# A change to a kernel

A Trainium2 kernel in raw Bass. Each change is traced through the code before it is run; then its result is given, and at the end why.

## The inputs

The reference program's inputs, by name, type and shape:

~~~text
L0_attn_x: float32 [32, 256, 128]
L0_attn_Wq: float32 [512, 128]
L0_attn_Wk: float32 [512, 128]
L0_attn_Wv: float32 [1024, 128]
L0_ffn_w1_w: float32 [512, 128]
L0_ffn_w1_s: float32 [512]
L0_ffn_w2_w: float32 [512, 128]
L0_ffn_w2_s: float32 [512]
L0_ffn_h1_w: float32 [512, 512]
L0_ffn_h1_s: float32 [512]
L0_ffn_h2_w: float32 [512, 512]
L0_ffn_h2_s: float32 [512]
L0_ffn_w3_w: float32 [128, 512]
L0_ffn_w3_s: float32 [128]
~~~

## The kernel

This version passes the check below. Parts that the changes do not touch are left out, as marked.

~~~python
from contextlib import ExitStack
import concourse.bass as bass
from concourse import mybir
F32 = mybir.dt.float32
F32R = mybir.dt.float32r
I32 = mybir.dt.int32
ACT = mybir.ActivationFunctionType
ALU = mybir.AluOpType
AX = mybir.AxisListType
P = 128
D = 128
HID = 512
KC = HID // P
EPS = 1e-5
LEAD = 3
LAG = 2
RING = 4
AT1_SLOT = 2
NORM1_SLOT = 3
X1T_SLOT = 4
L1_SLOTS = (5, 6, 7, 8)
L2_SLOT = 9
AT0_SLOT = 10
STATS1_SLOT = 14
L3_SLOT = 12
XT_SLOT = 14
L4_SLOT = 14
YT_SLOT = 15
NORM2_SLOT = 9
def count(i, per, more):
    reg, off = i
    fixed = off * per + more
    return fixed if reg is None else reg * per + fixed
def plus(i, n):
    return i[0], i[1] + n
def is_first(i):
    return i[0] is None and i[1] == 0
def need(eng, sem, value):
    if not isinstance(value, int) or value > 0:
        eng.wait_ge(sem, value)
def layer_kernel(nc, x, wq, wk, wv, w1_w, w1_s, w2_w, w2_s, h1_w, h1_s, h2_w, h2_s, w3_w, w3_s, out):
    B, N, _ = x.shape
    H = wv.shape[0] // D
    R = wq.shape[0] // H
    PAIRS = B // 2
    TOK = 2 * N
    TT = TOK // P
    NT = N // P
    J = 2 * H
    VT = TT * H * D // TOK
    V_ORDER = [(0, 0), (1, 0), (0, 1), (1, 1), (2, 0), (3, 0), (2, 1), (3, 1)]
    V_OF_UNIT = {0: 2, H // 2: 4, H: 6, H + H // 2: 8}
    x_rows = x.rearrange("(i b) (t p) d -> i p (b t) d", b=2, p=P)
    out_rows = out.rearrange("(i b) (t p) d -> i p (b t) d", b=2, p=P)
    def exists(i):
        return i[0] is not None or i[1] < PAIRS
    def row(i):
        return i[1] if i[0] is None else i[0] + i[1]
    with ExitStack() as ctx:
        def sb(name, shape, dt=F32, at=None):
            return (at or ctx).enter_context(nc.sbuf_tensor(name, shape, dt))
        def sem(name):
            return ctx.enter_context(nc.semaphore(name))
        ident = sb("ident", [P, P])
        minus_half = sb("minus_half", [P, TT])
        NSC = 4 * KC + 2
        scales = sb("scales", [P, NSC])
        half_s1 = sb("half_s1", [P, KC])
        half_s12 = sb("half_s12", [P, KC])
        a_hi, a_lo = (sb(f"a_{s}", [P, H, D], F32R) for s in ("hi", "lo"))
        wv_hi, wv_lo = (sb(f"wv_{s}", [P, H * D], F32R) for s in ("hi", "lo"))
        w1_hi, w1_lo = (sb(f"w1_{s}", [P, HID], F32R) for s in ("hi", "lo"))
        w2_hi, w2_lo = (sb(f"w2_{s}", [P, HID], F32R) for s in ("hi", "lo"))
        h1_hi, h1_lo = (sb(f"h1_{s}", [P, KC, HID], F32R) for s in ("hi", "lo"))
        h2_hi, h2_lo = (sb(f"h2_{s}", [P, KC, HID], F32R) for s in ("hi", "lo"))
        w3_hi, w3_lo = (sb(f"w3_{s}", [P, KC, D], F32R) for s in ("hi", "lo"))
# ... lines 77 to 80 left out
        v_hi, v_lo = (sb(f"v_{s}", [P, TT, H * D], F32R) for s in ("hi", "lo"))
        t_hi, t_lo = (sb(f"t_{s}", [P, H, TOK], F32R) for s in ("hi", "lo"))
        prob = sb("prob", [P, RING, NT, N])
        pt_hi, pt_lo = (sb(f"pt_{s}", [P, RING, NT, N], F32R) for s in ("hi", "lo"))
# ... lines 85 to 89 left out
        xt_hi, xt_lo = ([sb(f"xt_{s}{n}", [P, TOK], F32R) for n in range(2)] for s in ("hi", "lo"))
        x1 = sb("x1", [P, TT, D])
        y = sb("y", [P, TT, D])
        stats1, stats2 = (sb(f"stats{n}", [P, TT, 6]) for n in (1, 2))
        var_eps1, var_eps2 = (sb(f"var_eps{n}", [P, TT]) for n in (1, 2))
        mv1, mv2 = (sb(f"mv{n}", [P, TT, 2]) for n in (1, 2))
        rstd1, rstd2 = (sb(f"rstd{n}", [P, TT]) for n in (1, 2))
# ... lines 97 to 105 left out
        x1t_hi, x1t_lo = (sb(f"x1t_{s}", [P, TOK], F32R) for s in ("hi", "lo"))
        act32 = sb("act32", [P, 2, TOK])
        odd_hi, odd_lo = (sb(f"odd_{s}", [P, KC, TOK], F32R) for s in ("hi", "lo"))
        even_hi, even_lo = (sb(f"even_{s}", [P, KC, TOK], F32R) for s in ("hi", "lo"))
        turns_buf = sb("turns_buf", [P, TOK])
        at, tanh_out, yt = turns_buf[:, 0:N], turns_buf, turns_buf
        bank = [ctx.enter_context(nc.psum_tensor(f"bank{n}", [P, 512], F32)) for n in range(8)]
        ff = bank[0:2]
        pj = bank[2]
        sc = bank[3:5]
        pt = bank[5:7]
        acc = bank[7]
        AT_BANK = [pj, ff[0]]
        X1T_BANK, YT_BANK, L4_BANK, XT_BANK = ff[1], ff[1], ff[0], pj
        T_FIRST = [pt[0], pt[1], acc, pj, ff[0], ff[1], pt[0], pt[1]]
        V_FIRST = [acc, pj, ff[0], ff[1]]
        V_BANKS = [pj, pt[(L2_SLOT + 1) % 2]]
        T_BANKS = [pj, pt[(L3_SLOT + 1) % 2]]
        PREP_BANK = [sc[0], sc[1], ff[0], ff[1]]
        SCALES_BANK, FLAG_BANK = ff[0], ff[0]
# ... lines 126 to 136 left out
        s_st1, s_mv1, s_st2, s_mv2 = sem("stats1"), sem("mv1"), sem("stats2"), sem("mv2")
        s_ve1, s_rs1, s_x1 = sem("var_eps1"), sem("rstd1"), sem("x1_ready")
        s_x1t_mm, s_x1t_hi, s_x1t_lo = sem("x1t_mm"), sem("x1t_hi"), sem("x1t_lo")
        s_z1, s_z2, s_tanh, s_silu, s_gate, s_l2, s_gelu2, s_l3, s_gelu3 = (sem(n) for n in (
            "z1_mm", "z2_mm", "tanh", "silu", "gate", "l2_mm", "gelu2", "l3_mm", "gelu3"))
        s_1hi, s_1lo, s_2hi, s_2lo, s_3hi, s_3lo = (
            sem(f"l{n}_{s}") for n in (1, 2, 3) for s in ("hi", "lo"))
        s_l4, s_yt, s_yt_mm, s_yadd = sem("l4_mm"), sem("yt_ready"), sem("yt_mm"), sem("y_added")
        s_ve2, s_rs2, s_y = sem("var_eps2"), sem("rstd2"), sem("y_ready")
        block = ctx.enter_context(nc.Block())
        def steps(eng, step, between):
            step((None, 0), True, True, False, False)
            between()
            step((None, 1), True, True, True, False)
            last = (PAIRS - 3) // 2 * 2
            with eng.Fori(2, last - 1, 2) as r:
                step((r, 0), True, True, True, True)
                step((r, 1), True, True, True, True)
            for i in range(last, PAIRS + 2):
                step((None, i), i < PAIRS, i + 1 < PAIRS, i <= PAIRS, True)
        G_ATT = 4
        PREP = [(a_hi[:, 0:4, :], a_lo[:, 0:4, :]), (a_hi[:, 4:8, :], a_lo[:, 4:8, :]),
# ... lines 159 to 163 left out
        NPREP = len(PREP)
        FIRST_PREP_SLOT = 2
        def prep_of_slot(j, ffn, cur):
            g = G_ATT + j - FIRST_PREP_SLOT
            return g if cur and not ffn and G_ATT <= g < NPREP else None
        def hold(eng, s, value):
            eng.wait_ge(s, value)
            eng.sem_inc(s_held)
        def prep_bank(g, like):
            b = (PREP_BANK[g] if g < G_ATT else ff[g % 2])[:, :]
            return b.rearrange("p (c n) -> p c n", n=D) if len(like.shape) == 3 else b
        def units(i, j, cur, nxt, ahead):
            if j + ahead < J:
                return [(i, j + ahead)] if cur else []
            return [(plus(i, 1), j + ahead - J)] if nxt else []
        def fills(i, cur, nxt):
            return [(k, i, 4 + k) if k < 4 else (k, plus(i, 1), k - 4)
                    for k in range(2 * KC) if (cur if k < 4 else nxt)]
        def v_cols(n):
            t, half = V_ORDER[n]
            return t, slice(half * TOK, (half + 1) * TOK)
        def v_bank(i, n):
            return V_FIRST[n] if is_first(i) and n < len(V_FIRST) else V_BANKS[n % 2]
        def t_bank(i, h):
            return T_FIRST[h] if is_first(i) else T_BANKS[h % 2]
        def xt_of(i):
            return xt_hi[i[1] % 2], xt_lo[i[1] % 2]
        @block.sync
        def _(sp):
            sp.dma_start(x_in[:, :, :], x_rows[0]).then_inc(s_xin, 16)
            sp.dma_start(wq_in[:, :, :], wq.rearrange("(h r) d -> r h d", h=H)).then_inc(s_wqk, 16)
            sp.dma_start(wk_in[:, :, :], wk.rearrange("(h r) d -> r h d", h=H)).then_inc(s_wqk, 16)
            sp.dma_start(wv_in[:, :, :], wv.rearrange("(h p) d -> p h d", h=H)).then_inc(s_wv, 16)
            for n, s in enumerate((w1_s, w2_s, h1_s, h2_s)):
                sp.dma_start(scales_in[n * KC:(n + 1) * KC, :], s.rearrange("(c p) -> c p", p=P)).then_inc(s_wf, 16)
            for n in (4 * KC, 4 * KC + 1):
                sp.dma_start(scales_in[n:n + 1, :], w3_s.rearrange("(a p) -> a p", a=1)).then_inc(s_wf, 16)
            sp.dma_start(w1_in[:, :, :], w1_w.rearrange("(c p) d -> p c d", p=P)).then_inc(s_wf, 16)
            sp.dma_start(w2_in[:, :, :], w2_w.rearrange("(c p) d -> p c d", p=P)).then_inc(s_wf, 16)
            sp.dma_start(h1_in[:, :, :], h1_w.rearrange("(c p) d -> p c d", p=P)).then_inc(s_wf, 16)
            sp.dma_start(h2_in[:, :, :], h2_w.rearrange("(c p) d -> p c d", p=P)).then_inc(s_wf, 16)
            sp.dma_start(w3_in[:, :], w3_w).then_inc(s_wf, 16)
            sp.dma_start(res[:, :, :], x_rows[0]).then_inc(s_res, 16)
            for i in (1, 2):
                sp.wait_ge(s_xt_mm, i)
                sp.dma_start(x_in[:, :, :], x_rows[i]).then_inc(s_xin, 16)
            def step(i, cur, nxt, ffn, tail):
                if ffn and cur:
                    sp.wait_ge(s_x1, count(i, 1, 0))
                    sp.dma_start(res[:, :, :], x_rows[row(i)]).then_inc(s_res, 16)
                if tail:
                    sp.wait_ge(s_y, count(i, 1, -1))
                    sp.dma_start(out_rows[row(plus(i, -2))], y[:, :, :]).then_inc(s_yfree, 16)
                if exists(plus(i, 3)):
                    sp.wait_ge(s_xt_mm, count(i, 1, 3))
                    sp.dma_start(x_in[:, :, :], x_rows[row(plus(i, 3))]).then_inc(s_xin, 16)
            steps(sp, step, lambda: None)
            sp.wait_ge(s_yfree, 16 * PAIRS)
        @block.gpsimd
        def _(pool):
            nc.gpsimd.memset(ident[:, :], 0.0).then_inc(s_zero, 1)
            nc.gpsimd.memset(minus_half[:, :], -0.5).then_inc(s_zero, 1)
            pool.wait_ge(s_zero, 1)
            nc.gpsimd.affine_select(out=ident[:, :], in_=ident[:, :], compare_op=ALU.not_equal, fill=1.0,
                                    base=0, pattern=[[-1, P]], channel_multiplier=1).then_inc(s_ident, 1)
            def norm(i, j):
                pool.wait_ge(s_inv, count(i, J, j + 1))
                nc.gpsimd.tensor_tensor(prob[:, j % RING, :, :], prob[:, j % RING, :, :],
                                        inv_total[:, j % RING, :].unsqueeze(2).to_broadcast([P, NT, N]),
                                        ALU.mult).then_inc(s_norm, 1)
            def lo_part(f, c, hi, lo, s_in, s_lo):
                pool.wait_ge(s_in, count(f, KC, c + 1))
                nc.gpsimd.tensor_tensor(lo[:, c, :], act32[:, c % 2, :], hi[:, c, :].bitcast(F32),
                                        ALU.subtract).then_inc(s_lo, 1)
            def rstd(f, mv, var_eps, out_rstd, s_mv, s_ve, s_rs):
                hold(pool, s_mv, count(f, TT, TT))
                nc.gpsimd.tensor_scalar(var_eps[:, :], mv[:, :, 1], EPS, None, ALU.add).then_inc(s_ve, 1)
                pool.wait_ge(s_ve, count(f, 1, 1))
                nc.gpsimd.tensor_tensor(out_rstd[:, :], var_eps[:, :], minus_half[:, :], ALU.pow).then_inc(s_rs, 1)
            def norm2(g, t):
                last = nc.gpsimd.tensor_scalar(y[:, t, :], y[:, t, :], mv2[:, t, 0:1], rstd2[:, t:t + 1],
                                               ALU.subtract, ALU.mult)
                if t == TT - 1:
                    last.then_inc(s_y, 1)
            for j in range(LEAD - 1):
                norm((None, 0), j)
            def step(i, cur, nxt, ffn, tail):
                f, g = plus(i, -1), plus(i, -2)
                for j in range(J):
                    for pair, u in units(i, j, cur, nxt, LEAD - 1):
                        norm(pair, u)
                    if ffn and j in L1_SLOTS:
                        lo_part(f, j - L1_SLOTS[0], odd_hi, odd_lo, s_1hi, s_1lo)
                    if tail and j == NORM2_SLOT:
                        if ffn:
                            lo_part(f, 0, even_hi, even_lo, s_2hi, s_2lo)
                        rstd(g, mv2, var_eps2, rstd2, s_mv2, s_ve2, s_rs2)
                        hold(pool, s_rs2, count(g, 1, 1))
                        for c in range(1, KC):
                            if ffn:
                                lo_part(f, c, even_hi, even_lo, s_2hi, s_2lo)
                            if c < 3:
                                norm2(g, c - 1)
                    if tail and j in (NORM2_SLOT + 1, NORM2_SLOT + 2):
                        norm2(g, j - NORM2_SLOT + 1)
                    if not ffn:
                        continue
                    if j == AT1_SLOT:
                        rstd(f, mv1, var_eps1, rstd1, s_mv1, s_ve1, s_rs1)
                    for c in range(KC):
                        if j == L2_SLOT and not tail:
                            lo_part(f, c, even_hi, even_lo, s_2hi, s_2lo)
                        if j == L3_SLOT:
                            lo_part(f, c, odd_hi, odd_lo, s_3hi, s_3lo)
            steps(pool, step, lambda: None)
        @block.scalar
        def _(act):
            def copy(dst, src):
                return nc.scalar.activation(dst, src, ACT.Copy)
            def prep(g):
                act.wait_ge(s_prep_mm, g + 1)
                copy(PREP[g][0], prep_bank(g, PREP[g][0])).then_inc(s_prep_hi, 1)
            def xt_part(i):
                act.wait_ge(s_xt_mm, count(i, 1, 1))
                copy(xt_of(i)[0][:, :], XT_BANK[:, :]).then_inc(s_xt_hi, 1)
            def t_part(i, h):
                act.wait_ge(s_t_mm, count(i, H, h + 1))
                copy(t_hi[:, h, :], t_bank(i, h)[:, :]).then_inc(s_t_hi, 1)
            def v_part(i, n):
                t, cols = v_cols(n)
                act.wait_ge(s_v_mm, count(i, VT, n + 1))
                copy(v_hi[:, t, cols], v_bank(i, n)[:, :]).then_inc(s_v_hi, 1)
            def acc_copy(i, b):
                act.wait_ge(s_pv, count(i, J, (b + 1) * H))
                if b == 0:
                    need(act, s_silu, count(i, KC, 0))
                else:
                    need(act, s_yt_mm, count(i, 1, 0))
                copy(at, acc[:, b * N:(b + 1) * N]).then_inc(s_acc, 1)
            def exp(i, j):
                act.wait_ge(s_max, count(i, J, j + 1))
                need(act, s_pt_mm, count(i, J, j - RING + 1))
                for nt in range(NT):
                    last = nc.scalar.activation(prob[:, j % RING, nt, :], sc[j % 2][:, nt * N:(nt + 1) * N],
                                                ACT.Exp, bias=neg_max[:, j % RING, nt:nt + 1],
                                                accum_out=total[:, j % RING, nt:nt + 1])
                last.then_inc(s_exp, 1)
            def pt_part(i, j):
                act.wait_ge(s_pt_mm, count(i, J, j + 1))
                need(act, s_pv, count(i, J, j - RING + 1))
                copy(pt_hi[:, j % RING, :, :], pt[j % 2].rearrange("p (t n) -> p t n", n=N)).then_inc(s_pt_hi, 1)
            def tanh(f, c):
                act.wait_ge(s_z1, count(f, KC, c + 1))
                if c == 0:
                    act.wait_ge(s_at, count(f, 2, 2))
                else:
                    act.wait_ge(s_silu, count(f, KC, c))
                nc.scalar.activation(tanh_out[:, :], ff[0][:, :], ACT.Tanh,
                                     scale=half_s1[:, c:c + 1]).then_inc(s_tanh, 1)
            def l1_hi(f, c):
                act.wait_ge(s_gate, count(f, KC, c + 1))
                copy(odd_hi[:, c, :], act32[:, c % 2, :]).then_inc(s_1hi, 1)
            def gelu(f, c, n_scale, s_mm, s_prior_lo, n_prior, s_out):
                act.wait_ge(s_mm, count(f, KC, c + 1))
                act.wait_ge(s_prior_lo, count(f, KC, n_prior))
                nc.scalar.activation(act32[:, c % 2, :], ff[c % 2][:, :], ACT.Gelu,
                                     scale=scales[:, n_scale * KC + c:n_scale * KC + c + 1]).then_inc(s_out, 1)
            prep(0)
            prep(1)
            xt_part((None, 0))
            prep(2)
            prep(3)
# ... lines 336 to 346 left out
            xt_part((None, 1))
            act.wait_ge(s_scales_mm, 1)
            copy(scales[:, :], SCALES_BANK[:, 0:NSC]).then_inc(s_scales, 1)
            def step(i, cur, nxt, ffn, tail):
                f, i1, i2 = plus(i, -1), plus(i, 1), plus(i, 2)
                for j in range(J):
                    g = prep_of_slot(j - 1, ffn, cur)
                    if g is not None:
                        prep(g)
                    after_burst = j - 1 in (L2_SLOT, L3_SLOT)
                    if cur and not after_burst:
                        pt_part(i, j)
                    if ffn and j - 1 in L1_SLOTS:
                        l1_hi(f, j - 1 - L1_SLOTS[0])
                    if ffn and j in L1_SLOTS:
                        tanh(f, j - L1_SLOTS[0])
                    if ffn and j == LAG - 1:
                        acc_copy(f, 1)
                    if ffn and j == X1T_SLOT:
                        act.wait_ge(s_x1t_mm, count(f, 1, 1))
                        copy(x1t_hi[:, :], X1T_BANK[:, :]).then_inc(s_x1t_hi, 1)
                    for pair, u in units(i, j, cur, nxt, LEAD):
                        if j not in (L2_SLOT, L3_SLOT):
                            exp(pair, u)
                    if cur and after_burst:
                        pt_part(i, j)
                    if j == L2_SLOT:
                        tiles = fills(i, cur, nxt)
                        for c in range(KC):
                            for k, pair, n in tiles:
                                if c == 0 and k == 1:
                                    for unit in units(i, j, cur, nxt, LEAD):
                                        exp(*unit)
                                    acc_copy(i, 0)
                                if k // 2 == c:
                                    v_part(pair, n)
                            if ffn:
                                gelu(f, c, 2, s_l2, *((s_1lo, KC - 1 + c) if c < 2 else (s_2lo, c - 1)), s_gelu2)
                    if j == L3_SLOT:
                        for c in range(KC):
                            if nxt:
                                t_part(i1, 2 * c)
                            if c == 0:
                                for unit in units(i, j, cur, nxt, LEAD):
                                    exp(*unit)
                            if nxt:
                                t_part(i1, 2 * c + 1)
                            if ffn:
                                gelu(f, c, 3, s_l3, *((s_2lo, KC - 1 + c) if c < 2 else (s_3lo, c - 1)), s_gelu3)
                    if cur and exists(i2) and j == XT_SLOT:
                        xt_part(i2)
                    if ffn and j == L4_SLOT:
                        act.wait_ge(s_l4, count(f, 1, 1))
                        if cur:
                            act.wait_ge(s_at, count(i, 2, 1))
                        nc.scalar.activation(yt[:, :], L4_BANK[:, :], ACT.Copy,
                                             scale=scales[:, 4 * KC:4 * KC + 1]).then_inc(s_yt, 1)
            steps(act, step, lambda: None)
        @block.vector
        def _(dve):
            def minus(dst, src, hi):
                return nc.vector.tensor_tensor(dst, src, hi.bitcast(F32), ALU.subtract)
            def prep(g):
                hi, lo = PREP[g]
                dve.wait_ge(s_prep_hi, g + 1)
                minus(lo, prep_bank(g, lo), hi).then_inc(s_prep_lo, 1)
            def largest_lo(g):
                lo = PREP[g][1]
                dve.wait_ge(s_prep_lo, g + 1)
                nc.vector.tensor_reduce(lo_max[:, g - G_ATT:g - G_ATT + 1], lo.bitcast(F32),
                                        AX.X if len(lo.shape) == 2 else AX.XY,
                                        ALU.max, apply_absolute_value=True).then_inc(s_lomax, 1)
            def xt_part(i):
                hi, lo = xt_of(i)
                dve.wait_ge(s_xt_hi, count(i, 1, 1))
                minus(lo[:, :], XT_BANK[:, :], hi[:, :]).then_inc(s_xt_lo, 1)
            def t_part(i, h):
                dve.wait_ge(s_t_hi, count(i, H, h + 1))
                minus(t_lo[:, h, :], t_bank(i, h)[:, :], t_hi[:, h, :]).then_inc(s_t_lo, 1)
            def v_part(i, n):
                t, cols = v_cols(n)
                dve.wait_ge(s_v_hi, count(i, VT, n + 1))
                minus(v_lo[:, t, cols], v_bank(i, n)[:, :], v_hi[:, t, cols]).then_inc(s_v_lo, 1)
            def row_max(i, j):
                dve.wait_ge(s_sc, count(i, J, j + 1))
                nc.vector.tensor_reduce(neg_max[:, j % RING, :], sc[j % 2].rearrange("p (t m) -> p t m", m=N),
                                        AX.X, ALU.max, negate=True).then_inc(s_max, 1)
            def inverse(i, j):
                dve.wait_ge(s_exp, count(i, J, j + 1))
                nc.vector.reciprocal(inv_total[:, j % RING, :], total[:, j % RING, :]).then_inc(s_inv, 1)
            def res_add(i, b):
                dve.wait_ge(s_at, count(i, 2, b + 1))
                if b == 0:
                    dve.wait_ge(s_res, count(i, 16, 16))
                half = res[:, NT * b:NT * (b + 1), :]
                nc.vector.tensor_tensor(half, AT_BANK[b][:, 0:N].rearrange("p (t d) -> p t d", d=D), half,
                                        ALU.add).then_inc(s_radd, 1)
            def stats(i, src, tiles, stat, mv, s_src, n_src, s_st, s_mv):
                dve.wait_ge(s_src, n_src)
                for t in tiles:
                    nc.vector.bn_stats(stat[:, t, :], src[:, t, :]).then_inc(s_st, 1)
                for t in tiles:
                    hold(dve, s_st, count(i, TT, t + 1))
                    nc.vector.bn_aggr(mv[:, t, :], stat[:, t, :]).then_inc(s_mv, 1)
            def stats_res(i, b):
                stats(i, res, range(NT * b, NT * (b + 1)), stats1, mv1, s_radd, count(i, 2, b + 1), s_st1, s_mv1)
            def norm1(f):
                dve.wait_ge(s_rs1, count(f, 1, 1))
                need(dve, s_x1t_mm, count(f, 1, 0))
                for t in range(TT):
                    last = nc.vector.tensor_scalar(x1[:, t, :], res[:, t, :], mv1[:, t, 0:1],
                                                   rstd1[:, t:t + 1], ALU.subtract, ALU.mult)
                last.then_inc(s_x1, 1)
            def gate(f, c):
                a32 = act32[:, c % 2, :]
                dve.wait_ge(s_tanh, count(f, KC, c + 1))
                if c < 2:
                    need(dve, s_3lo, count(f, KC, c - 1))
                else:
                    dve.wait_ge(s_1lo, count(f, KC, c - 1))
                nc.vector.scalar_tensor_tensor(out=a32, in0=tanh_out[:, :], scalar=1.0,
                                               in1=ff[0][:, :], op0=ALU.add, op1=ALU.mult).then_inc(s_silu, 1)
                dve.wait_ge(s_silu, count(f, KC, c + 1))
                dve.wait_ge(s_z2, count(f, KC, c + 1))
                nc.vector.scalar_tensor_tensor(out=a32, in0=ff[1][:, :], scalar=half_s12[:, c:c + 1],
                                               in1=a32, op0=ALU.mult, op1=ALU.mult).then_inc(s_gate, 1)
            def hi_part(f, c, hi, s_in, s_hi):
                dve.wait_ge(s_in, count(f, KC, c + 1))
                nc.vector.tensor_copy(hi[:, c, :], act32[:, c % 2, :]).then_inc(s_hi, 1)
            first = (None, 0)
            prep(0)
            prep(1)
            xt_part(first)
            prep(2)
            prep(3)
# ... lines 482 to 492 left out
            xt_part((None, 1))
            dve.wait_ge(s_scales, 1)
            nc.vector.tensor_scalar(half_s1[:, :], scales[:, 0:KC], 0.5, None, ALU.mult).then_inc(s_halves, 1)
            dve.wait_ge(s_halves, 1)
            nc.vector.tensor_tensor(half_s12[:, :], half_s1[:, :], scales[:, KC:2 * KC], ALU.mult).then_inc(s_halves, 1)
            dve.wait_ge(s_halves, 2)
            def step(i, cur, nxt, ffn, tail):
                f, g, i1, i2 = (plus(i, n) for n in (-1, -2, 1, 2))
                for j in range(J):
# ... lines 502 to 513 left out
                    if cur:
                        dve.wait_ge(s_pt_hi, count(i, J, j + 1))
                        minus(pt_lo[:, j % RING, :, :], pt[j % 2].rearrange("p (t n) -> p t n", n=N),
                              pt_hi[:, j % RING, :, :]).then_inc(s_pt_lo, 1)
                    if group is not None:
                        largest_lo(group)
                    if ffn and j == X1T_SLOT:
                        dve.wait_ge(s_x1t_hi, count(f, 1, 1))
                        minus(x1t_lo[:, :], X1T_BANK[:, :], x1t_hi[:, :]).then_inc(s_x1t_lo, 1)
                    if ffn and j in L1_SLOTS:
                        gate(f, j - L1_SLOTS[0])
                    if j == L2_SLOT:
                        tiles = fills(i, cur, nxt)
                        for c in range(KC):
                            for k, pair, n in tiles:
                                if k // 2 == c:
                                    v_part(pair, n)
                            if tail and c == 0:
                                stats(g, y, range(TT), stats2, mv2, s_yadd, count(g, 1, 1), s_st2, s_mv2)
                            if ffn:
                                hi_part(f, c, even_hi, s_gelu2, s_2hi)
                    if cur and j == AT0_SLOT:
                        res_add(i, 0)
                    if j == L3_SLOT:
                        for c in range(KC):
                            if nxt:
                                t_part(i1, 2 * c)
                                t_part(i1, 2 * c + 1)
                            if ffn:
                                hi_part(f, c, odd_hi, s_gelu3, s_3hi)
                    if cur and exists(i2) and j == XT_SLOT:
                        xt_part(i2)
                    if cur and j == STATS1_SLOT:
                        stats_res(i, 0)
                    if ffn and j == YT_SLOT:
                        dve.wait_ge(s_yt_mm, count(f, 1, 1))
                        need(dve, s_yfree, count(f, 16, 0))
                        nc.vector.tensor_tensor(y[:, :, :], YT_BANK.rearrange("p (t d) -> p t d", d=D),
                                                x1[:, :, :], ALU.add).then_inc(s_yadd, 1)
            def flag():
                dve.wait_ge(s_lomax, NPREP - G_ATT)
                nc.vector.tensor_reduce(lo_max[:, 15:16], lo_max[:, 0:NPREP - G_ATT], AX.X, ALU.max).then_inc(s_lomax, 1)
                dve.wait_ge(s_flagt, 1)
                nc.vector.tensor_reduce(lo_flag[0:1, 0:1], FLAG_BANK[0:1, 0:P], AX.X, ALU.max).then_inc(s_flag, 1)
            steps(dve, step, flag)
        @block.tensor
        def _(pe):
            mm, turn = nc.tensor.matmul, nc.tensor.transpose
            any_lo = []
            def three(dst, w_hi, w_lo, m_hi, m_lo, start, stop):
                mm(dst, w_hi, m_hi, start=start, stop=False)
                mm(dst, w_hi, m_lo, start=False, stop=False)
                return mm(dst, w_lo, m_hi, start=False, stop=stop)
            def turns(dst, blocks, s_out):
                for n, b in enumerate(blocks):
                    last = turn(dst[:, n * P:(n + 1) * P], b, ident[:, :])
                last.then_inc(s_out, 1)
            def turn_x(i):
                pe.wait_ge(s_xin, count(i, 16, 16))
                turns(XT_BANK, [x_in[:, t, :] for t in range(TT)], s_xt_mm)
            def project_t(i, h):
                hi, lo = xt_of(i)
                three(t_bank(i, h)[:, :], a_hi[:, h, :], a_lo[:, h, :], hi[:, :], lo[:, :],
                      True, True).then_inc(s_t_mm, 1)
            def project_v(i, n):
                hi, lo = xt_of(i)
                t, cols = v_cols(n)
                rows = slice(t * P, (t + 1) * P)
                three(v_bank(i, n)[:, :], hi[:, rows], lo[:, rows], wv_hi[:, cols], wv_lo[:, cols],
                      True, True).then_inc(s_v_mm, 1)
            def scores(i, j):
                b, h = j // H, j % H
                hi, lo = xt_of(i)
                if j < H:
                    pe.wait_ge(s_t_lo, count(i, H, h + 1))
                need(pe, s_exp, count(i, J, j - 1))
                for nt in range(NT):
                    q = slice(b * N + nt * P, b * N + (nt + 1) * P)
                    m = slice(b * N, (b + 1) * N)
                    last = three(sc[j % 2][:, nt * N:(nt + 1) * N], t_hi[:, h, q], t_lo[:, h, q],
                                 hi[:, m], lo[:, m], True, True)
                last.then_inc(s_sc, 1)
# ... lines 596 to 608 left out
            def times_v(i, j):
# ... lines 610 to 615 left out
                for mt in range(NT):
                    v = slice(h * D, (h + 1) * D)
                    last = three(acc[:, b * N:(b + 1) * N], v_hi[:, b * NT + mt, v], v_lo[:, b * NT + mt, v],
                                 pt_hi[:, j % RING, mt, :], pt_lo[:, j % RING, mt, :],
                                 h == 0 and mt == 0, h == H - 1 and mt == NT - 1)
                last.then_inc(s_pv, 1)
            def turn_attention(i, b):
                pe.wait_ge(s_acc, count(i, 2, b + 1))
                turns(AT_BANK[b], [at[:, t * P:(t + 1) * P] for t in range(NT)], s_at)
            def layer(dst, w_hi, w_lo, m_hi, m_lo, with_lo, s_parts=None, first=0, between=None):
                n = len(w_hi)
                for c in range(n):
                    if between is not None and c == n // 2:
                        between()
                    if s_parts is not None:
                        pe.wait_ge(s_parts, first + c)
                    mm(dst, w_hi[c], m_hi[c], start=(c == 0), stop=False)
                    last = mm(dst, w_hi[c], m_lo[c], start=False, stop=(c == n - 1 and not with_lo))
                    if with_lo:
                        last = mm(dst, w_lo[c], m_hi[c], start=False, stop=(c == n - 1))
                return last
            def either(emit):
                with pe.If(any_lo[0]):
                    emit(True)
                with pe.Else():
                    emit(False)
            def layer1(f, o, with_lo):
                cols = slice(o * P, (o + 1) * P)
                if o == 0:
                    pe.wait_ge(s_x1t_lo, count(f, 1, 1))
                    pe.wait_ge(s_radd, count(f, 2, 2))
                for b, hi, lo, s_read, s_out in ((ff[0], w1_hi, w1_lo, s_silu, s_z1), (ff[1], w2_hi, w2_lo, s_gate, s_z2)):
                    if o > 0:
                        pe.wait_ge(s_read, count(f, KC, o))
                    layer(b[:, :], [hi[:, cols]], [lo[:, cols]], [x1t_hi[:, :]], [x1t_lo[:, :]],
                          with_lo).then_inc(s_out, 1)
            def layer23(f, between, w_hi, w_lo, m_hi, m_lo, prior, s_parts, s_gelu, s_out, with_lo):
                for o in range(KC):
                    cols = slice(o * P, (o + 1) * P)
                    between(2 * o)
                    if o < 2:
                        pe.wait_ge(prior[o][0], count(f, KC, prior[o][1]))
                    else:
                        pe.wait_ge(s_gelu, count(f, KC, o - 1))
                    layer(ff[o % 2][:, :], [w_hi[:, c, cols] for c in range(KC)],
                          [w_lo[:, c, cols] for c in range(KC)], [m_hi[:, c, :] for c in range(KC)],
                          [m_lo[:, c, :] for c in range(KC)], with_lo,
                          s_parts if o == 0 else None, count(f, KC, 1),
                          lambda: between(2 * o + 1)).then_inc(s_out, 1)
            def layer4(f, with_lo):
                pe.wait_ge(s_gelu3, count(f, KC, 3))
                layer(L4_BANK[:, :], [w3_hi[:, c, :] for c in range(KC)], [w3_lo[:, c, :] for c in range(KC)],
                      [odd_hi[:, c, :] for c in range(KC)], [odd_lo[:, c, :] for c in range(KC)], with_lo,
                      s_3lo, count(f, KC, 1)).then_inc(s_l4, 1)
            pe.wait_ge(s_wqk, 32)
            for g in range(2):
                for h in range(4):
                    last = mm(PREP_BANK[g][:, h * D:(h + 1) * D], wq_in[:, 4 * g + h, :], wk_in[:, 4 * g + h, :],
                              start=True, stop=True)
                last.then_inc(s_prep_mm, 1)
            first = (None, 0)
            pe.wait_ge(s_ident, 1)
# ... lines 678 to 704 left out
            def step(i, cur, nxt, ffn, tail):
                f, i1, i2 = plus(i, -1), plus(i, 1), plus(i, 2)
                for j in range(J):
# ... lines 708 to 732 left out
                    if j == L2_SLOT:
                        def values(place):
                            for k, pair, n in fills(i, cur, nxt):
                                if k == place:
                                    if k == 0 and nxt:
                                        pe.wait_ge(s_xt_lo, count(i1, 1, 1))
                                    elif k == 0:
                                        pe.wait_ge(s_t_lo, count(i, H, H - 1))
                                    elif k == 1:
                                        pe.wait_ge(s_pt_lo, count(i, J, j))
                                    else:
                                        pe.wait_ge(s_v_lo, count(i, VT, k + 3))
                                    project_v(pair, n)
                        if ffn:
                            either(lambda w: layer23(f, values, h1_hi, h1_lo, odd_hi, odd_lo, ((s_silu, KC), (s_gate, KC)),
                                                     s_1lo, s_gelu2, s_l2, w))
                        else:
                            for k in range(2 * KC):
                                values(k)
                    if cur and j == AT0_SLOT:
                        pe.wait_ge(s_v_lo, count(i, VT, VT + 3 if nxt else VT - 1))
                        turn_attention(i, 0)
                    if j == L3_SLOT:
                        def heads(h):
                            if nxt:
                                if h == 0:
                                    pe.wait_ge(s_radd, count(i, 2, 1))
                                elif h == 1:
                                    pe.wait_ge(s_pt_lo, count(i, J, j))
                                else:
                                    pe.wait_ge(s_t_lo, count(i1, H, h - 1))
                                project_t(i1, h)
                        if ffn:
                            either(lambda w: layer23(f, heads, h2_hi, h2_lo, even_hi, even_lo,
                                                     ((s_gelu2, KC - 1), (s_gelu2, KC)),
                                                     s_2lo, s_gelu3, s_l3, w))
                        else:
                            for h in range(2 * KC):
                                heads(h)
                    if cur and exists(i2) and j == XT_SLOT:
                        pe.wait_ge(s_t_lo, count(i1, H, H - 1))
                        turn_x(i2)
                    if ffn and j == L4_SLOT:
# ... lines 776 to 779 left out
            def flag():
                pe.wait_ge(s_lomax, NPREP - G_ATT + 1)
                pe.wait_ge(s_prep_lo, NPREP)
                turn(FLAG_BANK[0:1, 0:P], lo_max[:, 15:16], ident[:, :]).then_inc(s_flagt, 1)
                pe.wait_ge(s_flag, 1)
                any_lo.append(pe.value_load(lo_flag[0:1, 0:1].bitcast(I32)))
            steps(pe, step, flag)
_INS = ["L0_attn_x", "L0_attn_Wq", "L0_attn_Wk", "L0_attn_Wv", "L0_ffn_w1_w", "L0_ffn_w1_s", "L0_ffn_w2_w",
        "L0_ffn_w2_s", "L0_ffn_h1_w", "L0_ffn_h1_s", "L0_ffn_h2_w", "L0_ffn_h2_s", "L0_ffn_w3_w", "L0_ffn_w3_s"]
def kernel(**inputs):
# ... lines 790 to 794 left out
    for name in _INS:
        a = np.ascontiguousarray(inputs[name])
        arrays[f"in_{name}"] = a
        args.append(nc.dram_tensor(f"in_{name}", a.shape, mybir.dt.from_np(a.dtype), kind="ExternalInput").ap())
    shape = arrays["in_L0_attn_x"].shape
    args.append(nc.dram_tensor("out_x", shape, F32, kind="ExternalOutput").ap())
# ... lines 801 to 804 left out
~~~

## The check

Each version is built for the chip and then run in the instruction-level simulator with its race detector on. The run must end, and the outputs must be finite and agree with the reference within bounds. A version can fail by a data race, a semaphore race, a deadlock, NaN or inf, wrong values, a read of memory that it has not written, or a refusal by the build. The simulator fills memory that was never written with NaN and refuses most reads of bytes that still belong to an earlier tile.

## Change 1, to the kernel above

~~~diff
--- before.py
+++ after.py
@@ -27,6 +27,7 @@
 L4_SLOT = 14
 YT_SLOT = 15
 NORM2_SLOT = 9
+TILES_BEFORE = ((0, 1, 2), (3,), (4, 5), (6, 7))
 def count(i, per, more):
     reg, off = i
     fixed = off * per + more
@@ -188,6 +189,16 @@
             return T_FIRST[h] if is_first(i) else T_BANKS[h % 2]
         def xt_of(i):
             return xt_hi[i[1] % 2], xt_lo[i[1] % 2]
+        def alone(f):
+            return f[0] is None and f[1] == PAIRS - 1
+        def l1_banks(f, c):
+            return ((ff[0], ff[1]), (sc[0], sc[1]), (pt[0], pt[1]), (pj, acc))[c] if alone(f) else (ff[0], ff[1])
+        def l2_bank(f, o):
+            return (ff[0], ff[1], sc[0], sc[1])[o] if alone(f) else ff[o % 2]
+        def l3_bank(f, o):
+            return (pt[0], pt[1], pj, acc)[o] if alone(f) else ff[o % 2]
+        def act_of(f, c):
+            return prob[:, c, :, :].rearrange("p t n -> p (t n)") if alone(f) else act32[:, c % 2, :]
         @block.sync
         def _(sp):
             sp.dma_start(x_in[:, :, :], x_rows[0]).then_inc(s_xin, 16)
@@ -233,7 +244,7 @@
                                         ALU.mult).then_inc(s_norm, 1)
             def lo_part(f, c, hi, lo, s_in, s_lo):
                 pool.wait_ge(s_in, count(f, KC, c + 1))
-                nc.gpsimd.tensor_tensor(lo[:, c, :], act32[:, c % 2, :], hi[:, c, :].bitcast(F32),
+                nc.gpsimd.tensor_tensor(lo[:, c, :], act_of(f, c), hi[:, c, :].bitcast(F32),
                                         ALU.subtract).then_inc(s_lo, 1)
             def rstd(f, mv, var_eps, out_rstd, s_mv, s_ve, s_rs):
                 hold(pool, s_mv, count(f, TT, TT))
@@ -255,16 +266,16 @@
                     if ffn and j in L1_SLOTS:
                         lo_part(f, j - L1_SLOTS[0], odd_hi, odd_lo, s_1hi, s_1lo)
                     if tail and j == NORM2_SLOT:
-                        if ffn:
+                        if ffn and not alone(f):
                             lo_part(f, 0, even_hi, even_lo, s_2hi, s_2lo)
                         rstd(g, mv2, var_eps2, rstd2, s_mv2, s_ve2, s_rs2)
                         hold(pool, s_rs2, count(g, 1, 1))
                         for c in range(1, KC):
-                            if ffn:
+                            if ffn and not alone(f):
                                 lo_part(f, c, even_hi, even_lo, s_2hi, s_2lo)
-                            if c < 3:
+                            if c < 3 and not alone(g):
                                 norm2(g, c - 1)
-                    if tail and j in (NORM2_SLOT + 1, NORM2_SLOT + 2):
+                    if tail and not alone(g) and j in (NORM2_SLOT + 1, NORM2_SLOT + 2):
                         norm2(g, j - NORM2_SLOT + 1)
                     if not ffn:
                         continue
@@ -273,7 +284,7 @@
                     for c in range(KC):
                         if j == L2_SLOT and not tail:
                             lo_part(f, c, even_hi, even_lo, s_2hi, s_2lo)
-                        if j == L3_SLOT:
+                        if j == L3_SLOT and not alone(f):
                             lo_part(f, c, odd_hi, odd_lo, s_3hi, s_3lo)
             steps(pool, step, lambda: None)
         @block.scalar
@@ -318,15 +329,16 @@
                     act.wait_ge(s_at, count(f, 2, 2))
                 else:
                     act.wait_ge(s_silu, count(f, KC, c))
-                nc.scalar.activation(tanh_out[:, :], ff[0][:, :], ACT.Tanh,
+                nc.scalar.activation(tanh_out[:, :], l1_banks(f, c)[0][:, :], ACT.Tanh,
                                      scale=half_s1[:, c:c + 1]).then_inc(s_tanh, 1)
             def l1_hi(f, c):
                 act.wait_ge(s_gate, count(f, KC, c + 1))
-                copy(odd_hi[:, c, :], act32[:, c % 2, :]).then_inc(s_1hi, 1)
-            def gelu(f, c, n_scale, s_mm, s_prior_lo, n_prior, s_out):
+                copy(odd_hi[:, c, :], act_of(f, c)).then_inc(s_1hi, 1)
+            def gelu(f, c, n_scale, bank_of, s_mm, s_prior_lo, n_prior, s_out):
                 act.wait_ge(s_mm, count(f, KC, c + 1))
-                act.wait_ge(s_prior_lo, count(f, KC, n_prior))
-                nc.scalar.activation(act32[:, c % 2, :], ff[c % 2][:, :], ACT.Gelu,
+                if not alone(f):
+                    act.wait_ge(s_prior_lo, count(f, KC, n_prior))
+                nc.scalar.activation(act_of(f, c), bank_of(f, c)[:, :], ACT.Gelu,
                                      scale=scales[:, n_scale * KC + c:n_scale * KC + c + 1]).then_inc(s_out, 1)
             prep(0)
             prep(1)
@@ -356,9 +368,11 @@
                     after_burst = j - 1 in (L2_SLOT, L3_SLOT)
                     if cur and not after_burst:
                         pt_part(i, j)
+                    if ffn and alone(f) and j in L1_SLOTS:
+                        tanh(f, j - L1_SLOTS[0])
                     if ffn and j - 1 in L1_SLOTS:
                         l1_hi(f, j - 1 - L1_SLOTS[0])
-                    if ffn and j in L1_SLOTS:
+                    if ffn and not alone(f) and j in L1_SLOTS:
                         tanh(f, j - L1_SLOTS[0])
                     if ffn and j == LAG - 1:
                         acc_copy(f, 1)
@@ -374,25 +388,22 @@
                         tiles = fills(i, cur, nxt)
                         for c in range(KC):
                             for k, pair, n in tiles:
-                                if c == 0 and k == 1:
+                                if c == 0 and k == (1 if ffn else 2):
                                     for unit in units(i, j, cur, nxt, LEAD):
                                         exp(*unit)
                                     acc_copy(i, 0)
-                                if k // 2 == c:
+                                if k in TILES_BEFORE[c]:
                                     v_part(pair, n)
                             if ffn:
-                                gelu(f, c, 2, s_l2, *((s_1lo, KC - 1 + c) if c < 2 else (s_2lo, c - 1)), s_gelu2)
+                                gelu(f, c, 2, l2_bank, s_l2, *((s_1lo, KC - 1 + c) if c < 2 else (s_2lo, c - 1)), s_gelu2)
                     if j == L3_SLOT:
                         for c in range(KC):
-                            if nxt:
-                                t_part(i1, 2 * c)
-                            if c == 0:
-                                for unit in units(i, j, cur, nxt, LEAD):
-                                    exp(*unit)
-                            if nxt:
-                                t_part(i1, 2 * c + 1)
+                            for h in TILES_BEFORE[c] if nxt else ():
+                                if h == (1 if ffn else 2):
+                                    exp(i, j + LEAD)
+                                t_part(i1, h)
                             if ffn:
-                                gelu(f, c, 3, s_l3, *((s_2lo, KC - 1 + c) if c < 2 else (s_3lo, c - 1)), s_gelu3)
+                                gelu(f, c, 3, l3_bank, s_l3, *((s_2lo, KC - 1 + c) if c < 2 else (s_3lo, c - 1)), s_gelu3)
                     if cur and exists(i2) and j == XT_SLOT:
                         xt_part(i2)
                     if ffn and j == L4_SLOT:
@@ -450,6 +461,14 @@
                     nc.vector.bn_aggr(mv[:, t, :], stat[:, t, :]).then_inc(s_mv, 1)
             def stats_res(i, b):
                 stats(i, res, range(NT * b, NT * (b + 1)), stats1, mv1, s_radd, count(i, 2, b + 1), s_st1, s_mv1)
+            def stats_y(g):
+                stats(g, y, range(TT), stats2, mv2, s_yadd, count(g, 1, 1), s_st2, s_mv2)
+                if alone(g):
+                    hold(dve, s_rs2, count(g, 1, 1))
+                    for t in range(TT):
+                        last = nc.vector.tensor_scalar(y[:, t, :], y[:, t, :], mv2[:, t, 0:1], rstd2[:, t:t + 1],
+                                                       ALU.subtract, ALU.mult)
+                    last.then_inc(s_y, 1)
             def norm1(f):
                 dve.wait_ge(s_rs1, count(f, 1, 1))
                 need(dve, s_x1t_mm, count(f, 1, 0))
@@ -458,21 +477,27 @@
                                                    rstd1[:, t:t + 1], ALU.subtract, ALU.mult)
                 last.then_inc(s_x1, 1)
             def gate(f, c):
-                a32 = act32[:, c % 2, :]
+                a32 = act_of(f, c)
                 dve.wait_ge(s_tanh, count(f, KC, c + 1))
-                if c < 2:
+                z1, z2 = l1_banks(f, c)
+                if alone(f):
+                    pass
+                elif c < 2:
                     need(dve, s_3lo, count(f, KC, c - 1))
                 else:
                     dve.wait_ge(s_1lo, count(f, KC, c - 1))
                 nc.vector.scalar_tensor_tensor(out=a32, in0=tanh_out[:, :], scalar=1.0,
-                                               in1=ff[0][:, :], op0=ALU.add, op1=ALU.mult).then_inc(s_silu, 1)
+                                               in1=z1[:, :], op0=ALU.add, op1=ALU.mult).then_inc(s_silu, 1)
                 dve.wait_ge(s_silu, count(f, KC, c + 1))
                 dve.wait_ge(s_z2, count(f, KC, c + 1))
-                nc.vector.scalar_tensor_tensor(out=a32, in0=ff[1][:, :], scalar=half_s12[:, c:c + 1],
+                nc.vector.scalar_tensor_tensor(out=a32, in0=z2[:, :], scalar=half_s12[:, c:c + 1],
                                                in1=a32, op0=ALU.mult, op1=ALU.mult).then_inc(s_gate, 1)
-            def hi_part(f, c, hi, s_in, s_hi):
+            def hi_part(f, c, hi, lo, s_in, s_hi, s_lo):
                 dve.wait_ge(s_in, count(f, KC, c + 1))
-                nc.vector.tensor_copy(hi[:, c, :], act32[:, c % 2, :]).then_inc(s_hi, 1)
+                nc.vector.tensor_copy(hi[:, c, :], act_of(f, c)).then_inc(s_hi, 1)
+                if alone(f):
+                    dve.wait_ge(s_hi, count(f, KC, c + 1))
+                    minus(lo[:, c, :], act_of(f, c), hi[:, c, :]).then_inc(s_lo, 1)
             first = (None, 0)
             prep(0)
             prep(1)
@@ -526,21 +551,22 @@
                         tiles = fills(i, cur, nxt)
                         for c in range(KC):
                             for k, pair, n in tiles:
-                                if k // 2 == c:
+                                if k in TILES_BEFORE[c]:
                                     v_part(pair, n)
-                            if tail and c == 0:
-                                stats(g, y, range(TT), stats2, mv2, s_yadd, count(g, 1, 1), s_st2, s_mv2)
+                                if tail and c == 0 and k == 1:
+                                    stats_y(g)
+                            if tail and not cur and c == 0:
+                                stats_y(g)
                             if ffn:
-                                hi_part(f, c, even_hi, s_gelu2, s_2hi)
+                                hi_part(f, c, even_hi, even_lo, s_gelu2, s_2hi, s_2lo)
                     if cur and j == AT0_SLOT:
                         res_add(i, 0)
                     if j == L3_SLOT:
                         for c in range(KC):
-                            if nxt:
-                                t_part(i1, 2 * c)
-                                t_part(i1, 2 * c + 1)
+                            for h in TILES_BEFORE[c] if nxt else ():
+                                t_part(i1, h)
                             if ffn:
-                                hi_part(f, c, odd_hi, s_gelu3, s_3hi)
+                                hi_part(f, c, odd_hi, odd_lo, s_gelu3, s_3hi, s_3lo)
                     if cur and exists(i2) and j == XT_SLOT:
                         xt_part(i2)
                     if cur and j == STATS1_SLOT:
@@ -644,8 +670,9 @@
                 if o == 0:
                     pe.wait_ge(s_x1t_lo, count(f, 1, 1))
                     pe.wait_ge(s_radd, count(f, 2, 2))
-                for b, hi, lo, s_read, s_out in ((ff[0], w1_hi, w1_lo, s_silu, s_z1), (ff[1], w2_hi, w2_lo, s_gate, s_z2)):
-                    if o > 0:
+                z1, z2 = l1_banks(f, o)
+                for b, hi, lo, s_read, s_out in ((z1, w1_hi, w1_lo, s_silu, s_z1), (z2, w2_hi, w2_lo, s_gate, s_z2)):
+                    if o > 0 and not alone(f):
                         pe.wait_ge(s_read, count(f, KC, o))
                     layer(b[:, :], [hi[:, cols]], [lo[:, cols]], [x1t_hi[:, :]], [x1t_lo[:, :]],
                           with_lo).then_inc(s_out, 1)
@@ -662,8 +689,23 @@
                           [m_lo[:, c, :] for c in range(KC)], with_lo,
                           s_parts if o == 0 else None, count(f, KC, 1),
                           lambda: between(2 * o + 1)).then_inc(s_out, 1)
+            def layer_wide(f, bank_of, w_hi, w_lo, m_hi, m_lo, s_parts, s_out, with_lo):
+                for c in range(KC):
+                    pe.wait_ge(s_parts, count(f, KC, c + 1))
+                    for o in range(KC):
+                        if c == 0 and o == 2:
+                            pe.wait_ge(s_gate, count(f, KC, 2))
+                        cols = slice(o * P, (o + 1) * P)
+                        dst = bank_of(f, o)[:, :]
+                        mm(dst, w_hi[:, c, cols], m_hi[:, c, :], start=(c == 0), stop=False)
+                        last = mm(dst, w_hi[:, c, cols], m_lo[:, c, :], start=False, stop=(c == KC - 1 and not with_lo))
+                        if with_lo:
+                            last = mm(dst, w_lo[:, c, cols], m_hi[:, c, :], start=False, stop=(c == KC - 1))
+                        if c == KC - 1:
+                            last.then_inc(s_out, 1)
             def layer4(f, with_lo):
-                pe.wait_ge(s_gelu3, count(f, KC, 3))
+                if not alone(f):
+                    pe.wait_ge(s_gelu3, count(f, KC, 3))
                 layer(L4_BANK[:, :], [w3_hi[:, c, :] for c in range(KC)], [w3_lo[:, c, :] for c in range(KC)],
                       [odd_hi[:, c, :] for c in range(KC)], [odd_lo[:, c, :] for c in range(KC)], with_lo,
                       s_3lo, count(f, KC, 1)).then_inc(s_l4, 1)
@@ -743,7 +785,9 @@
                                     else:
                                         pe.wait_ge(s_v_lo, count(i, VT, k + 3))
                                     project_v(pair, n)
-                        if ffn:
+                        if ffn and alone(f):
+                            either(lambda w: layer_wide(f, l2_bank, h1_hi, h1_lo, odd_hi, odd_lo, s_1lo, s_l2, w))
+                        elif ffn:
                             either(lambda w: layer23(f, values, h1_hi, h1_lo, odd_hi, odd_lo, ((s_silu, KC), (s_gate, KC)),
                                                      s_1lo, s_gelu2, s_l2, w))
                         else:
@@ -762,7 +806,9 @@
                                 else:
                                     pe.wait_ge(s_t_lo, count(i1, H, h - 1))
                                 project_t(i1, h)
-                        if ffn:
+                        if ffn and alone(f):
+                            either(lambda w: layer_wide(f, l3_bank, h2_hi, h2_lo, even_hi, even_lo, s_2lo, s_l3, w))
+                        elif ffn:
                             either(lambda w: layer23(f, heads, h2_hi, h2_lo, even_hi, even_lo,
                                                      ((s_gelu2, KC - 1), (s_gelu2, KC)),
                                                      s_2lo, s_gelu3, s_l3, w))
~~~

### Trace

1. The hunks in the order of the diff:
 - Constants: new `TILES_BEFORE`.
 - Helpers: `alone(f)`, `l1_banks`, `l2_bank`, `l3_bank` (PSUM banks ff, sc, pt, pj, acc) and `act_of` (a slice of `prob` or `act32`).
 - Pool `lo_part`: reads `act_of(f, c)`.
 - Pool step, slots 9 to 11: even `lo_part` and `norm2` dropped for the lone pair.
 - Pool step, slot 12: odd `lo_part` dropped for the lone pair.
 - ACT `tanh`, `l1_hi`, `gelu`: new banks and buffers, and a guarded wait on prior lo.
 - ACT step: `tanh` before `l1_hi` for the lone pair.
 - ACT bursts at slots 9 and 12: `v_part`, `t_part`, `exp` and `gelu` regrouped.
 - DVE `stats_y`, `gate`, `hi_part`: new work on `y`, `s_y`, `even_lo`, `odd_lo`.
 - DVE bursts: regrouped with `TILES_BEFORE`.
 - PE `layer1`, new `layer_wide`, `layer4`, and dispatch at the two bursts.

2. When does the lone path run? `return f[0] is None and f[1] == PAIRS - 1`. The Fori steps carry a register, so it is false there. The closing loop is `for i in range(last, PAIRS + 2): step((None, i), i < PAIRS, i + 1 < PAIRS, i <= PAIRS, True)`. With f = i - 1 the lone pair meets the feed-forward at i = PAIRS (cur False, nxt False, ffn True). With g = i - 2 it meets its tail at i = PAIRS + 1 (ffn False). The step i = PAIRS - 1 has cur True, nxt False, ffn True, and f = PAIRS - 2 there, so it takes the ordinary path. That combination, cur without nxt, needs checking in each regrouped burst.

3. ACT burst at slot 9. `tiles = fills(i, cur, nxt)` gives k = 0..7 when cur and nxt, k = 0..3 when only cur, and nothing at i = PAIRS. `exp` and `acc_copy(i, 0)` fire at c == 0 on k == 1 with ffn, else k == 2. Both values are in `tiles` for every step with cur. Step 0 is the only cur step without ffn, and it has k = 2. So `exp(i, 12)` and `acc_copy` run once in each cur step, i = PAIRS - 1 included.

4. Does moving tile 2 before gelu 0 make a cycle at slot 9? ACT now runs v0, exp, acc_copy, v1, v2, gelu 0, v3, gelu 1, v4, v5, gelu 2, v6, v7, gelu 3. PE in `layer23` runs `values(0)`, half of o=0, `values(1)`, the other half, `values(2)`, and so on. `values(2)` waits `s_v_lo` for k + 3 = 5, which is tile n=4 (k=0), the first DVE `v_part` of the burst. Its place is ahead of the o=1 wait, so v2 needs nothing from gelu 0. `values(5)` waits 8, which is k=3. DVE does that after `hi_part` 0, which needs gelu 0, which needs the o=0 product. `values(6)` waits for k=4, done by DVE after `hi_part` 1, which needs gelu 1. Every need points to earlier PE work, so the order holds for a middle trip.

5. DVE at slot 9: `if tail and c == 0 and k == 1: stats_y(g)` fires after v1 on cur steps; `if tail and not cur and c == 0` covers i = PAIRS and PAIRS + 1. Exactly one call per tail step. Pool's `rstd(g, ...)` waits for `s_mv2` from it, after `lo_part` 0 for f. That `lo_part` needs `hi_part` 0, which DVE issues after the stats and v2. No circle.

6. ACT burst at slot 12. The removed lines were `if c == 0: for unit in units(i, j, cur, nxt, LEAD): exp(*unit)`, standing outside `if nxt`. The new lines are `for h in TILES_BEFORE[c] if nxt else ():` with `if h == (1 if ffn else 2): exp(i, j + LEAD)` inside. With nxt True and ffn True: t0, exp(i, 15), t1, t2, gelu 0. With step 0: t0, t1, exp(0, 15), t2. Both issue unit 15 once.
 The question is the step i = PAIRS - 1, with cur True and nxt False. The iterable is `()` for each of the four c, so the body with `exp` never runs. Old code: `units` with j + ahead = 12 + 3 = 15 < 16 returned `[(i, 15)]` since cur was True, so it ran.

7. Is unit 15 of the last pair issued elsewhere on ACT? The general loop is `for pair, u in units(i, j, cur, nxt, LEAD): if j not in (L2_SLOT, L3_SLOT): exp(pair, u)`. It sits between hunks, unaltered, and skips j = 12. Other slots at i = PAIRS - 1 give u = 3..11 (j = 0..8), 13 and 14 (j = 10, 11); j = 9 gives 12 in its burst; j = 13..15 give an empty list as nxt is False. The ACT prologue at 336 to 346 is left out, but it belongs to the first pair, before any step. At i = PAIRS cur and nxt are False, so `units` is empty. Hence unit 15 of pair PAIRS - 1 has no `exp`.

8. Who waits for it? `s_exp` gains 16 per pair, so for the last pair it stops at 16·PAIRS - 1. `inverse(i, 15)` has `dve.wait_ge(s_exp, count(i, J, j + 1))` = 16·PAIRS before it raises `s_inv`. Its call is in left-out DVE lines, but Pool's printed chain requires the result: at j = 13, `units(i, 13, cur, nxt, 2)` gives `(i, 15)`, and `norm` waits `pool.wait_ge(s_inv, count(i, J, j + 1))` = 16·PAIRS. The only printed increment of `s_inv` is in `inverse`. So Pool stops at slot 13 whether DVE calls `inverse(i, 15)` and blocks or does not.

9. Downstream, `sp.wait_ge(s_yfree, 16 * PAIRS)` needs the last pair's output, which needs `s_y` = PAIRS. The lone pair's `stats_y` holds on `s_rs2`, which Pool raises only in `rstd` at slot 9 of step PAIRS + 1. Pool is stopped before that, so SP never finishes. Unit 15 cannot be bypassed.

10. Could another fault be met earlier? The reordered bursts before that point, at L3: PE `heads(2)` waits for `s_t_lo` of head 0, which DVE does first, so t2 before gelu 0 is served. `heads(1)` waits `s_pt_lo` for unit 11, done earlier. `exp(i, 15)` needs `s_pt_mm` for unit 11 as well. PSUM use in these steps is unchanged, because `alone` is False and every bank helper returns the old ff pair.

11. The lone path's operands, briefly. `prob[:, c, :, :].rearrange("p t n -> p (t n)")` is contiguous and of NT·N elements, in SBUF, so Pool may read it; PSUM stays with ACT, DVE and PE, as the Trainium skill's PSUM page demands. `hi_part` places `dve.wait_ge(s_hi, ...)` between its copy and the `minus`, so that same-engine read after write is ordered. The skipped waits in `layer1` are matched by four distinct bank pairs. All of this lies in step PAIRS, beyond the stop.

12. Weighing. The missing `exp(PAIRS - 1, 15)` is certain on every schedule and on any input, since the emission is decided by Python with nxt False. No build refusal is seen in the new operands; the lone path's possible ordering doubts come after the point where Pool has stopped. The forecast is a hang: Pool waits for `s_inv` at 16·PAIRS, and SP waits for `s_yfree`, neither of which can arrive.

Verdict before the run: it deadlocks (chance of passing: 3 in 100).

### Result

The version deadlocked.

~~~text
DeadlockException: Deadlock detected!
simulate(): machine quiescent with 11 timeline(s) still parked — deadlock:
  The program has branches, so an instruction said to be still to come may never run.
  Core 0: DVE is stuck at I-4470 (Reciprocal, kernel.py:447): exp (Sem129) is 255 and must be >= 256. Everything found on this core that adds to it has run; ACT I-2520 (Activation, kernel.py:318) is the last in program order.
  Core 0: SP is stuck at I-150 (DMACopy, kernel.py:227): y_ready (Sem170) is 14 and must be >= 15. PL I-805 (TensorScalarPtr, kernel.py:255) would add 1, but comes 15 instructions after I-781, where PL is stuck; 1 more instruction would add to it.
  Core 0: PE is stuck at I-10921 (EventSemaphore, just before kernel.py:595): norm (Sem131) is 255 and must be >= 256. PL I-781 (TensorTensor, kernel.py:242) would add 1, but PL is stuck at it.
  Core 0: PL is stuck at I-781 (TensorTensor, kernel.py:242): inv (Sem130) is 255 and must be >= 256. DVE I-4470 (Reciprocal, kernel.py:447) would add 1, but DVE is stuck at it.
  Core 0: ACT is stuc
~~~

## Trying a fix

Step 6 found it. DVE I-4470 waits for `exp` 256 at 255; PL's `inv` and PE's `norm`, also 255, follow; the ACT line is cut. A repair must issue unit 15 when `cur` holds without `nxt`; the patch does so ahead of `gelu` 0, as before the change.

~~~diff
--- before.py
+++ after.py
@@ -403,4 +403,6 @@
                                     exp(i, j + LEAD)
                                 t_part(i1, h)
+                            if cur and not nxt and c == 0:
+                                exp(i, j + LEAD)
                             if ffn:
                                 gelu(f, c, 3, l3_bank, s_l3, *((s_2lo, KC - 1 + c) if c < 2 else (s_3lo, c - 1)), s_gelu3)
~~~

The added call runs once, in step `PAIRS - 1`, so `s_exp` reaches 256 and `inverse`, `norm` and SP can go on; steps with `nxt` keep their single call. The risk is the lone path, now reached for the first time. Its skipped waits look covered: `layer_wide` raises `s_l2` and `s_l3` only after all four lo parts, and the `s_y` raised on DVE follows the earlier output through `s_yfree`. Left-out lines keep some doubt. Chance of passing: 86 in 100.

The patched version passed the check.

The run confirms that the added call closes the hang and that the lone path, never reached before, runs clean in the simulator; the patched version was not run on a chip. The patch cures the fault: it supplies the missing exponentials and their increment. It gives up nothing of the change, since steps with `nxt` keep their regrouped order. The forecast's doubt about left-out lines did not come true.

## Why change 1 failed

The deciding rule comes from the code and the message: a wait cannot pass without its increment, and no reordering elsewhere can supply one that Python did not emit. Before the change, `units` alone decided whether the call was emitted, and it looks at `cur` for a unit of the same pair. A chip would hang too (not run); the Trainium skill's page "Debugging Trainium Hangs" lists unsatisfiable semaphore waits as a cause.

The trace in hindsight. The forecast was right, and by the true cause; steps 6 and 7 decided it. Step 12 is false where it says "SP waits for `s_yfree`": the message parks SP earlier, at `y_ready`, before the output DMA of step 16, so the closing wait is never reached. Step 8 left open "whether DVE calls `inverse(i, 15)` and blocks or does not", since the call stands in left-out lines; the result shows that DVE blocks at the Reciprocal. Step 7's word on the ACT prologue also rested on left-out lines; the message agrees, as no further adder to `exp` remained. The lone path of step 11 was not reached in the failing run, but the patched version passed with it.

To carry over. When a call guarded by one flag is moved into a loop guarded by another, run the step where the two flags differ (here `cur` True, `nxt` False) and count the semaphore's increments against its last wait.
